# Edge-count phase: edge buffers moved into the count-log region, five-deep one-hot buffering with a delayed window add, and the count transpose feed split between VectorE and ScalarE

A Trainium2 kernel in raw Bass, reviewed for correctness before it was run.

## The reference

~~~python
import numpy as np
import jax
import jax.numpy as jnp
def _softmax(x, axis=-1):
    return jax.nn.softmax(x, axis=axis)
def _gelu(x):
    return jax.nn.gelu(x, approximate=True)
def _silu(x):
    return jax.nn.silu(x)
def _sigmoid(x):
    return jax.nn.sigmoid(x)
def _layernorm(x, axis=-1, eps=1e-05):
    m = jnp.mean(x, axis=axis, keepdims=True)
    v = jnp.var(x, axis=axis, keepdims=True)
    return (x - m) / jnp.sqrt(v + eps)
def _scatter_add(tgt, idx, src, axis=0):
    return tgt.at[idx].add(src)
def _segment_sum(src, seg, n):
    return jax.ops.segment_sum(src, seg, n)
kernel_name = 'mk_gnn_resnorm_d2_gnn_r8_5178b4'
def setup_inputs(seed: int=0):
    np.random.seed(seed)
    _w = jnp.asarray
    def _rec_inputs():
        import jax
        import jax.numpy as jnp
        _gk = jax.random.key(seed)
        x = -0.000364 + 1 * jax.random.normal(jax.random.fold_in(_gk, 1), (1250, 768), jnp.float32)
        _s = jax.random.randint(jax.random.fold_in(_gk, 2), (10000,), 0, 1250, jnp.int32)
        _d = jax.random.randint(jax.random.fold_in(_gk, 3), (10000,), 0, 1250, jnp.int32)
        _loop = jnp.arange(1250, dtype=jnp.int32)
        src = jnp.concatenate([_s, _d, _loop])
        dst = jnp.concatenate([_d, _s, _loop])
        _o = jnp.argsort(dst, stable=True)
        src = src[_o]
        dst = dst[_o]
        return (x, src, dst)
    x, src, dst = _rec_inputs()
    def _L0_gnn_setup():
        import jax, jax.numpy as jnp
        import numpy as np
        N = 2500
        DEG = 16
        E = N * DEG
        H = 12
        DIN = 64
        DOUT = 64
        NEG_SLOPE = 0.2
        key = jax.random.key(seed)
        k_h, k_src, k_w, k_al, k_ar, k_wr = jax.random.split(key, 6)
        std = 1.414 * np.sqrt(2.0 / (DIN + DOUT))
        h = jax.random.normal(k_h, (N, H * DIN), dtype=jnp.float32)
        src = jax.random.randint(k_src, (E,), 0, N, dtype=jnp.int64)
        dst = jnp.repeat(jnp.arange(N, dtype=jnp.int64), DEG)
        W = jax.random.normal(k_w, (DOUT, DIN), dtype=jnp.float32) * std
        attn_l = jax.random.normal(k_al, (1, H, DOUT), dtype=jnp.float32) * std
        attn_r = jax.random.normal(k_ar, (1, H, DOUT), dtype=jnp.float32) * std
        W_res = jax.random.normal(k_wr, (DOUT, DIN), dtype=jnp.float32) * std
        return {'h': h, 'src': src, 'dst': dst, 'W': W, 'attn_l': attn_l, 'attn_r': attn_r, 'W_res': W_res}
    _L0_gnn_all = _L0_gnn_setup()
    _L0_gnn_in = {k: v for k, v in _L0_gnn_all.items() if k in ('W', 'attn_l', 'attn_r', 'W_res')}
    del _L0_gnn_all
    def _L1_gnn_setup():
        import jax, jax.numpy as jnp
        import numpy as np
        N_NODES = 2500
        N_EDGES = 20000
        IN_DIM = 768
        HID = 256
        HEADS = 4
        OUT_DIM = 768
        LN_EPS = 1e-05
        def _add_self_loops(edge_index, n):
            loop = jnp.arange(n, dtype=edge_index.dtype)
            return jnp.concatenate([edge_index, jnp.stack([loop, loop])], axis=1)
        def gat_conv(x, edge_index, W, a_src, a_dst, bias, heads, out_ch, concat):
            n = x.shape[0]
            ei = _add_self_loops(edge_index, n)
            src, dst = (ei[0], ei[1])
            xl = (x @ W).reshape(n, heads, out_ch)
            alpha_src = jnp.einsum('nhc,hc->nh', xl, a_src)
            alpha_dst = jnp.einsum('nhc,hc->nh', xl, a_dst)
            e = jax.nn.leaky_relu(alpha_src[src] + alpha_dst[dst], 0.2)
            m = jax.ops.segment_max(e, dst, num_segments=n)
            e = jnp.exp(e - m[dst])
            s = jax.ops.segment_sum(e, dst, num_segments=n)
            alpha = e / (s[dst] + 1e-16)
            msg = xl[src] * alpha[:, :, None]
            out = jax.ops.segment_sum(msg, dst, num_segments=n)
            out = out.reshape(n, heads * out_ch) if concat else out.mean(axis=1)
            return out + bias
        def layer_norm(x, g, b):
            mu = jnp.mean(x, axis=-1, keepdims=True)
            var = jnp.var(x, axis=-1, keepdims=True)
            return (x - mu) * jax.lax.rsqrt(var + LN_EPS) * g + b
        key = jax.random.key(seed)
        ks = jax.random.split(key, 16)
        s = 0.02
        HC = HID * HEADS
        return {'x': jax.random.normal(ks[0], (N_NODES, IN_DIM), jnp.float32), 'edge_index': jax.random.randint(ks[1], (2, N_EDGES), 0, N_NODES, jnp.int64 if jax.config.jax_enable_x64 else jnp.int32), 'W1': jax.random.normal(ks[2], (IN_DIM, HC), jnp.float32) * s, 'a_src1': jax.random.normal(ks[3], (HEADS, HID), jnp.float32) * s, 'a_dst1': jax.random.normal(ks[4], (HEADS, HID), jnp.float32) * s, 'b1': jnp.zeros((HC,), jnp.float32), 'g1': jnp.ones((HC,), jnp.float32), 'be1': jnp.zeros((HC,), jnp.float32), 'Wr1': jax.random.normal(ks[5], (IN_DIM, HC), jnp.float32) * s, 'br1': jnp.zeros((HC,), jnp.float32), 'W2': jax.random.normal(ks[6], (HC, OUT_DIM), jnp.float32) * s, 'a_src2': jax.random.normal(ks[7], (1, OUT_DIM), jnp.float32) * s, 'a_dst2': jax.random.normal(ks[8], (1, OUT_DIM), jnp.float32) * s, 'b2': jnp.zeros((OUT_DIM,), jnp.float32), 'g2': jnp.ones((OUT_DIM,), jnp.float32), 'be2': jnp.zeros((OUT_DIM,), jnp.float32), 'Wr2': jax.random.normal(ks[9], (HC, OUT_DIM), jnp.float32) * s, 'br2': jnp.zeros((OUT_DIM,), jnp.float32)}
    _L1_gnn_all = _L1_gnn_setup()
    _L1_gnn_in = {k: v for k, v in _L1_gnn_all.items() if k in ('W1', 'a_src1', 'a_dst1', 'b1', 'g1', 'be1', 'Wr1', 'br1', 'W2', 'a_src2', 'a_dst2', 'b2', 'g2', 'be2', 'Wr2', 'br2')}
    del _L1_gnn_all
    return {'x': x, 'src': src, 'dst': dst, 'L0_gnn_W': _L0_gnn_in['W'], 'L0_gnn_attn_l': _L0_gnn_in['attn_l'], 'L0_gnn_attn_r': _L0_gnn_in['attn_r'], 'L0_gnn_W_res': _L0_gnn_in['W_res'], 'L1_gnn_W1': _L1_gnn_in['W1'], 'L1_gnn_a_src1': _L1_gnn_in['a_src1'], 'L1_gnn_a_dst1': _L1_gnn_in['a_dst1'], 'L1_gnn_b1': _L1_gnn_in['b1'], 'L1_gnn_g1': _L1_gnn_in['g1'], 'L1_gnn_be1': _L1_gnn_in['be1'], 'L1_gnn_Wr1': _L1_gnn_in['Wr1'], 'L1_gnn_br1': _L1_gnn_in['br1'], 'L1_gnn_W2': _L1_gnn_in['W2'], 'L1_gnn_a_src2': _L1_gnn_in['a_src2'], 'L1_gnn_a_dst2': _L1_gnn_in['a_dst2'], 'L1_gnn_b2': _L1_gnn_in['b2'], 'L1_gnn_g2': _L1_gnn_in['g2'], 'L1_gnn_be2': _L1_gnn_in['be2'], 'L1_gnn_Wr2': _L1_gnn_in['Wr2'], 'L1_gnn_br2': _L1_gnn_in['br2']}
def reference(x, src, dst, L0_gnn_W, L0_gnn_attn_l, L0_gnn_attn_r, L0_gnn_W_res, L1_gnn_W1, L1_gnn_a_src1, L1_gnn_a_dst1, L1_gnn_b1, L1_gnn_g1, L1_gnn_be1, L1_gnn_Wr1, L1_gnn_br1, L1_gnn_W2, L1_gnn_a_src2, L1_gnn_a_dst2, L1_gnn_b2, L1_gnn_g2, L1_gnn_be2, L1_gnn_Wr2, L1_gnn_br2):
    import jax
    import jax.numpy as jnp
    def _L0_gnn_ref(h, src, dst, W, attn_l, attn_r, W_res):
        import jax, jax.numpy as jnp
        import numpy as np
        N = 2500
        DEG = 16
        E = N * DEG
        H = 12
        DIN = 64
        DOUT = 64
        NEG_SLOPE = 0.2
        n = h.shape[0]
        hv = h.reshape(n, H, DIN)
        ft = jnp.einsum('nhd,od->nho', hv, W)
        a1 = jnp.sum(ft * attn_l, axis=-1)
        a2 = jnp.sum(ft * attn_r, axis=-1)
        e = jax.nn.leaky_relu(a1[src] + a2[dst], negative_slope=NEG_SLOPE)
        m = jax.ops.segment_max(e, dst, num_segments=n)
        m = jnp.where(jnp.isfinite(m), m, 0.0)
        w = jnp.exp(e - m[dst])
        denom = jax.ops.segment_sum(w, dst, num_segments=n)
        alpha = w / jnp.maximum(denom[dst], 1e-16)
        msg = alpha[:, :, None] * ft[src]
        agg = jax.ops.segment_sum(msg, dst, num_segments=n)
        res = jnp.einsum('nhd,od->nho', hv, W_res)
        out = jax.nn.relu((agg + res).reshape(n, H * DOUT))
        return out
    def _L1_gnn_ref(x, edge_index, W1, a_src1, a_dst1, b1, g1, be1, Wr1, br1, W2, a_src2, a_dst2, b2, g2, be2, Wr2, br2):
        import jax, jax.numpy as jnp
        import numpy as np
        N_NODES = 2500
        N_EDGES = 20000
        IN_DIM = 768
        HID = 256
        HEADS = 4
        OUT_DIM = 768
        LN_EPS = 1e-05
        def _add_self_loops(edge_index, n):
            loop = jnp.arange(n, dtype=edge_index.dtype)
            return jnp.concatenate([edge_index, jnp.stack([loop, loop])], axis=1)
        def gat_conv(x, edge_index, W, a_src, a_dst, bias, heads, out_ch, concat):
            n = x.shape[0]
            ei = _add_self_loops(edge_index, n)
            src, dst = (ei[0], ei[1])
            xl = (x @ W).reshape(n, heads, out_ch)
            alpha_src = jnp.einsum('nhc,hc->nh', xl, a_src)
            alpha_dst = jnp.einsum('nhc,hc->nh', xl, a_dst)
            e = jax.nn.leaky_relu(alpha_src[src] + alpha_dst[dst], 0.2)
            m = jax.ops.segment_max(e, dst, num_segments=n)
            e = jnp.exp(e - m[dst])
            s = jax.ops.segment_sum(e, dst, num_segments=n)
            alpha = e / (s[dst] + 1e-16)
            msg = xl[src] * alpha[:, :, None]
            out = jax.ops.segment_sum(msg, dst, num_segments=n)
            out = out.reshape(n, heads * out_ch) if concat else out.mean(axis=1)
            return out + bias
        def layer_norm(x, g, b):
            mu = jnp.mean(x, axis=-1, keepdims=True)
            var = jnp.var(x, axis=-1, keepdims=True)
            return (x - mu) * jax.lax.rsqrt(var + LN_EPS) * g + b
        h0 = x
        h = gat_conv(x, edge_index, W1, a_src1, a_dst1, b1, HEADS, HID, True)
        h = layer_norm(h, g1, be1)
        h = jax.nn.relu(h)
        h = h + (h0 @ Wr1 + br1)
        h1 = h
        h = gat_conv(h, edge_index, W2, a_src2, a_dst2, b2, 1, OUT_DIM, False)
        h = layer_norm(h, g2, be2)
        h = h + (h1 @ Wr2 + br2)
        return h
    edge_index = jnp.stack([src, dst])
    x = _layernorm(x + _L0_gnn_ref(x, src, dst, L0_gnn_W, L0_gnn_attn_l, L0_gnn_attn_r, L0_gnn_W_res), axis=-1)
    x = _layernorm(x + _L1_gnn_ref(x, edge_index, L1_gnn_W1, L1_gnn_a_src1, L1_gnn_a_dst1, L1_gnn_b1, L1_gnn_g1, L1_gnn_be1, L1_gnn_Wr1, L1_gnn_br1, L1_gnn_W2, L1_gnn_a_src2, L1_gnn_a_dst2, L1_gnn_b2, L1_gnn_g2, L1_gnn_be2, L1_gnn_Wr2, L1_gnn_br2), axis=-1)
    return x
_drawn_inputs = setup_inputs
def setup_inputs(seed=0):
    import zlib
    import numpy as np
    out = dict(_drawn_inputs(seed))
    spreads = {'L1_gnn_b1': (0.0, 0.1),
     'L1_gnn_g1': (1.0, 0.2),
     'L1_gnn_be1': (0.0, 0.1),
     'L1_gnn_br1': (0.0, 0.1),
     'L1_gnn_b2': (0.0, 0.1),
     'L1_gnn_g2': (1.0, 0.2),
     'L1_gnn_be2': (0.0, 0.1),
     'L1_gnn_br2': (0.0, 0.1)}
    factors = {}
    for name, (base, spread) in spreads.items():
        noise = np.random.default_rng([zlib.crc32(name.encode()), seed]).standard_normal(out[name].shape)
        drawn = base * np.exp(spread * noise) if base else spread * noise
        out[name] = jnp.asarray(drawn.astype(out[name].dtype))
    for name, factor in factors.items():
        out[name] = (out[name] * factor).astype(out[name].dtype)
    return out
~~~

## The kernel before

This version passed the check below.

Parts that the change does not touch are left out, as marked.

~~~python
from contextlib import ExitStack
import concourse.bass as bass
from concourse import mybir
F32 = mybir.dt.float32
BF16 = mybir.dt.bfloat16
F16 = mybir.dt.float16
I32 = mybir.dt.int32
U16 = mybir.dt.uint16
ALU = mybir.AluOpType
ACT = mybir.ActivationFunctionType
AX = mybir.AxisListType.X
P = 128
BANK = 512
NO_EDGE_FACTOR = 1.0e29
MAX_FLOOR = -1.0e29
SLOPE = 0.2
LN_EPS = 1e-5
LN_TINY = 2.0 ** -60
class Counter:
    def __init__(self, handle):
        self.handle = handle
        self.value = 0
    def now(self):
        return self, self.value
class Queue:
    def __init__(self):
        self.steps = []
        self.reached = {}
    def after(self, *events):
        for event in events:
# ... lines 31 to 33 left out
            if self.reached.get(counter, 0) < value:
                self.reached[counter] = value
                self.steps.append(lambda e, c=counter, v=value: e.wait_ge(c.handle, v))
        return self
    def run(self, step, counter=None, by=1):
        if counter is None:
            self.steps.append(step)
            return None
        counter.value += by
        self.steps.append(lambda e: step(e).then_inc(counter.handle, by))
        return counter.now()
    def play(self, engine):
        for step in self.steps:
            step(engine)
def gnn_kernel(nc, x, src, dst, W0, attn_l, attn_r, Wres, W1, a_src1, a_dst1, b1, g1, be1, Wr1, br1,
               W2, a_src2, a_dst2, b2, g2, be2, Wr2, br2, out):
    N, D = x.shape
    E = src.shape[0]
    C0 = W0.shape[0]
    H0 = D // C0
    H1, C1 = a_src1.shape
    HC = H1 * C1
    NT = (N + P - 1) // P
    KT = D // P
    KH = HC // P
    EP = 125
    ET = E // EP
    assert EP * ET == E and ET % 2 == 0 and 2 * C0 == P and HC == 2 * BANK
    rows = [min(P, N - i * P) for i in range(NT)]
    pieces = [(c, min(BANK, N - c)) for c in range(0, N, BANK)]
    units = [range(0, 4), range(4, 7), range(7, 10)]
    RING = 8
    GT = 5
    GROUPS = ET // GT
    WIN = 64
    assert GROUPS * GT == ET and GROUPS % 2 == 0 and NT % 2 == 0 and (NT // 2) * WIN <= BANK
    x1_dram = nc.dram_tensor("x1_spill", (N, D), F32, kind="Internal").ap()
    base_dram = nc.dram_tensor("base_spill", (N, D), F32, kind="Internal").ap()
    with ExitStack() as ctx:
        def sbuf(name, free, dt=F32, parts=P):
            return ctx.enter_context(nc.sbuf_tensor(name, [parts] + list(free), dt))
        def counter(name):
            return Counter(ctx.enter_context(nc.semaphore(name)))
        LC = sbuf("LC", [NT, N])
        LC2 = LC[:, :, :].rearrange("p a b -> p (a b)")
        R1 = sbuf("R1", [10240])
        R2 = sbuf("R2", [10240])
        R3 = sbuf("R3", [2 * NT * D])
        rowbuf = sbuf("rowbuf", [2, N])
        colbuf = sbuf("colbuf", [3, BANK])
        ident = sbuf("ident", [P])
        off_diag = sbuf("off_diag", [P])
        att = sbuf("att", [NT, 2 * H0])
        diag_count = sbuf("diag_count", [NT])
        diag_ln = sbuf("diag_ln", [NT])
        row_max = sbuf("row_max", [RING])
        stats = sbuf("stats", [2, 12])
        moments = sbuf("moments", [NT, 2])
# ... lines 92 to 94 left out
        recip = sbuf("recip", [8])
        psum = ctx.enter_context(nc.psum_tensor("psum", [P, 8, BANK], F32))
        banks = [psum[:, b, :] for b in range(8)]
        turn_banks, misc_banks, acc_banks = banks[0:2], banks[2:4], banks[4:8]
        def view(region, start, shape, dt=F32, parts=P):
            n = 1
            for s in shape:
                n *= s
            words = n if dt == F32 or dt == I32 else n // 2
            ap = region[0:parts, start:start + words]
            if dt != F32:
                ap = ap.bitcast(dt)
            if len(shape) == 2:
                ap = ap.rearrange("p (a b) -> p a b", a=shape[0])
            if len(shape) == 3:
                ap = ap.rearrange("p (a b c) -> p a b c", a=shape[0], b=shape[1])
            return ap
        CT = view(R1, 0, [NT, N], U16)
        at = NT * N // 2
        turned = [view(R1, at + b * NT * P, [NT, P]) for b in range(2)]
        iota_h = view(R1, at, [N], F16)
        at += N // 2
        hot_full = [view(R1, at + b * (N // 2), [N], BF16, EP) for b in range(2)]
        at += N
        hot_part = [view(R1, at + b * P, [2 * P], BF16, EP) for b in range(2)]
        at += 2 * P
        zeros = view(R1, at, [BANK], BF16, EP)
        at += BANK // 2
        src_f, dst_f, dst_rel = (view(R1, at + k * ET, [ET], F32, EP) for k in range(3))
        at += 3 * ET
        base_all = view(R1, at, [GROUPS], F32, EP)
        base_i = view(R1, at + GROUPS, [GROUPS + 1], I32, 1)
        at += 2 * GROUPS + 1
        base_row = view(R1, at, [2 * GROUPS], F32, 1)
        at += 2 * GROUPS
        group_ends = view(R1, at, [2], F32, GROUPS)
        assert at + 2 <= RING * N and 2 * NT * P + NT * N // 2 <= RING * N
        edge_rows = [(0, P), (P, ET - P)]
        edges_i = [view(LC2, k * EP, [EP], I32) for k in range(4)]
        edges_f = [view(LC2, (4 + k) * EP, [EP], F32) for k in range(4)]
        groups_i = view(LC2, 8 * EP, [GT * EP], I32, GROUPS)
        groups_f = view(LC2, (8 + GT) * EP, [GT * EP], F32, GROUPS)
        iota_i = view(LC2, (8 + 2 * GT) * EP, [N], I32)
        x_in = view(R2, 0, [NT, D])
        xT = view(R3, 0, [KT, N])
        ft = view(R2, 0, [NT, H0, C0 + 1])
        acc0 = view(R3, NT * D, [NT, D])
        W0_twice = view(R2, NT * D, [2, C0], F32, C0)
        Wres_twice = view(R2, NT * D + P, [2, C0], F32, C0)
        attn_in = view(R2, NT * D + 2 * P, [C0], F32, 2 * H0)
        attnT = view(R2, NT * D + 3 * P, [2 * H0], F32, C0)
        ring = view(R1, 0, [RING, N])
        x0 = view(R3, 0, [NT, D])
        aggT = [view(R3, b * BANK, [BANK], F32, C0 + 1) for b in range(2)]
        q = {n: Queue() for n in ("sync", "pe", "act", "dve", "pool")}
        sync, pe, act, dve, pool = (q[n] for n in ("sync", "pe", "act", "dve", "pool"))
        def load(name, dst_ap, src_ap, *waits):
            c = counter("dma_" + name)
            sync.after(*waits)
            return sync.run(lambda e: e.dma_start(dst_ap, src_ap), c, 16)
        def rows_in(name, tile_ap, dram, *waits):
            full = (NT - 1) * P
            a = load(name + "_full", tile_ap[:, 0:NT - 1, :],
                     dram[0:full, :].rearrange("(t p) d -> p t d", p=P), *waits)
            b = load(name + "_last", tile_ap[0:rows[-1], NT - 1, :], dram[full:N, :])
            return a, b
        def spread(vec, parts=P):
            return vec.partition_broadcast(parts)
        ev_edges = []
        for k, ids in enumerate((dst, src)):
            for r, (t0, n) in enumerate(edge_rows):
                ev_edges.append(load(f"edges_{k}_{r}", edges_i[2 * k + r][0:n, :],
                                     ids[t0 * EP:(t0 + n) * EP].rearrange("(t p) -> t p", p=EP)))
        ev_groups = load("dst_groups", groups_i, dst.rearrange("(g e) -> g e", g=GROUPS))
        ev_w = [load("w0a", W0_twice[:, 0, :], W0), load("w0b", W0_twice[:, 1, :], W0),
                load("wra", Wres_twice[:, 0, :], Wres), load("wrb", Wres_twice[:, 1, :], Wres),
# ... lines 171 to 173 left out
        c_pool = counter("pool_done")
        pool.run(lambda e: e.iota(iota_i, [[1, N]], base=0, channel_multiplier=0), c_const)
        pool.run(lambda e: e.memset(ident[:, :], 0.0), c_const)
        pool.run(lambda e: e.memset(off_diag[:, :], 1.0), c_const)
        ev = pool.run(lambda e: e.memset(zeros, 0.0), c_const)
        pool.after(ev)
        pool.run(lambda e: e.affine_select(out=ident[:, :], in_=ident[:, :], compare_op=ALU.not_equal, fill=1.0,
                                           base=0, pattern=[[-1, P]], channel_multiplier=1), c_const)
        pool.run(lambda e: e.affine_select(out=off_diag[:, :], in_=off_diag[:, :], compare_op=ALU.not_equal,
                                           fill=0.0, base=0, pattern=[[-1, P]], channel_multiplier=1), c_const)
        pool.run(lambda e: e.memset(minus_half[:, :], -0.5), c_const)
        pool.run(lambda e: e.memset(att[:, :, :], 0.0), c_const)
        pool.run(lambda e: e.memset(row_max[:, :], 0.0), c_const)
        ev_CT0 = pool.run(lambda e: e.memset(R1[:, 0:NT * N // 2], 0.0), counter("counts_zero"))
        ev_const = pool.run(lambda e: e.memset(tiny[:, :], LN_TINY), c_const)
        c_dve = counter("dve_done")
        c_act = counter("act_done")
        c_pe = counter("pe_done")
        dve.after(ev_const, *ev_edges, ev_groups)
        dve.run(lambda e: e.tensor_copy(groups_f, groups_i), c_dve)
        for k in range(4):
            n = edge_rows[k % 2][1]
            ev = dve.run(lambda e, k=k, n=n: e.tensor_copy(edges_f[k][0:n, :], edges_i[k][0:n, :]), c_dve)
        ev_edges_f = ev
        dve.after(ev)
        dve.run(lambda e: e.tensor_copy(iota_h, iota_i), c_dve)
        dve.run(lambda e: e.tensor_reduce(group_ends[:, 0:1], groups_f, AX, ALU.min), c_dve)
        ev = dve.run(lambda e: e.tensor_reduce(group_ends[:, 1:2], groups_f, AX, ALU.max), c_dve)
        dve.after(ev)
        ev = dve.run(lambda e: e.tensor_scalar(group_ends[:, 0:1], group_ends[:, 0:1], float(N - WIN), None, ALU.min),
                     c_dve)
        dve.after(ev)
        ev_ends = dve.run(lambda e: e.tensor_tensor(group_ends[:, 1:2], group_ends[:, 1:2], group_ends[:, 0:1],
                                                    ALU.subtract), c_dve)
        pe.after(ev_const, ev_edges_f)
        for k in range(2):
            for r, (t0, n) in enumerate(edge_rows):
                pe.run(lambda e, k=k, r=r, t0=t0, n=n: e.transpose(
                    banks[k][0:EP, t0:t0 + n], edges_f[2 * k + r][0:n, :], ident[0:n, 0:n]))
        pe.after(ev_ends)
        pe.run(lambda e: e.transpose(banks[2][0:1, 0:GROUPS], group_ends[:, 0:1], ident[0:GROUPS, 0:GROUPS]))
        pe.run(lambda e: e.transpose(banks[2][0:1, P:P + GROUPS], group_ends[:, 1:2], ident[0:GROUPS, 0:GROUPS]))
        ev = pe.run(lambda e: e.matmul(banks[4][0:EP, 0:GROUPS], group_ends[:, 0:1].to_broadcast([GROUPS, EP]),
                                       ident[0:GROUPS, 0:GROUPS], start=True, stop=True), c_pe)
        dve.after(ev)
        dve.run(lambda e: e.tensor_copy(base_i[:, 0:GROUPS], banks[2][0:1, 0:GROUPS]), c_dve)
        ev = dve.run(lambda e: e.tensor_reduce(base_row[:, 0:1], banks[2][0:1, P:P + GROUPS], AX, ALU.max), c_dve)
        dve.after(ev)
        ev_span = dve.run(lambda e: e.tensor_copy(base_i[:, GROUPS:GROUPS + 1], base_row[:, 0:1]), c_dve)
        dve.run(lambda e: e.tensor_copy(dst_f, banks[0][0:EP, 0:ET]), c_dve)
        dve.run(lambda e: e.tensor_copy(src_f, banks[1][0:EP, 0:ET]), c_dve)
        ev = dve.run(lambda e: e.tensor_copy(base_all, banks[4][0:EP, 0:GROUPS]), c_dve)
        dve.after(ev)
        ev_rel = dve.run(lambda e: e.tensor_tensor(
            dst_rel.rearrange("p (g t) -> p g t", t=GT), dst_f.rearrange("p (g t) -> p g t", t=GT),
            base_all.unsqueeze(2).to_broadcast([EP, GROUPS, GT]), ALU.subtract), c_dve)
        c_win_hot, c_win_free = counter("win_hot_ready"), counter("win_hot_free")
        c_win_sum, c_win_added = counter("win_sum_ready"), counter("win_sum_added")
        c_all_hot, c_all_free = counter("all_hot_ready"), counter("all_hot_free")
        c_all_sum, c_all_kept = counter("all_sum_ready"), counter("all_sum_kept")
        c_counted = counter("edges_counted")
        win_sum = [psum[:, 4 * b:4 * b + 2, 0:(NT // 2) * WIN] for b in range(2)]
        all_sum = [[banks[0], banks[1], banks[2]], [banks[4], banks[5], banks[6]]]
        span = {}
        def load_span(e):
            e.wait_ge(c_dve.handle, ev_span[1])
            span[e.engine] = e.value_load(base_i[0:1, GROUPS:GROUPS + 1], min_val=0, max_val=N)
        def windows_dve(e):
            with e.Fori(0, GROUPS // 2) as r:
                for half in range(2):
                    for j in range(GT):
                        t = r * (2 * GT) + (half * GT + j)
                        buf = (half * GT + j) % 2
                        e.wait_ge(c_win_free.handle, t + 1)
                        e.tensor_scalar(hot_full[buf], iota_h[0:EP, :], src_f[:, bass.ds(t, 1)], None, ALU.is_equal)
                        e.tensor_scalar(hot_part[buf][:, 0:WIN], iota_h[0:EP, 0:WIN], dst_rel[:, bass.ds(t, 1)],
                                        None, ALU.is_equal).then_inc(c_win_hot.handle, 1)
                    g = r * 2 + half
                    e.wait_ge(c_win_sum.handle, g + 1)
                    base = e.value_load(base_i[0:1, bass.ds(g, 1)], min_val=0, max_val=N - WIN)
                    window = CT[:, :, bass.ds(base, WIN)].rearrange("p (b i) w -> p b i w", b=2)
                    e.wait_ge(c_win_added.handle, g + 2)
                    e.tensor_tensor(window, window, psum_window(half), ALU.add).then_inc(c_win_added.handle, 1)
        def psum_window(half):
            return psum[:, 4 * half:4 * half + 2, 0:(NT // 2) * WIN].rearrange("p b (i w) -> p b i w", w=WIN)
        def all_dve(e):
            for g in range(NT // 2):
                with e.Fori(0, ET // 2) as r:
                    for buf in range(2):
                        e.wait_ge(c_all_free.handle, r * 2 + (g * ET + buf + 1))
                        t = r * 2 + buf
                        e.tensor_scalar(hot_full[buf], iota_h[0:EP, :], dst_f[:, bass.ds(t, 1)], None, ALU.is_equal)
                        e.tensor_scalar(hot_part[buf], iota_h[0:EP, 0:2 * P], src_f[:, bass.ds(t, 1)],
                                        None, ALU.is_equal).then_inc(c_all_hot.handle, 1)
                e.wait_ge(c_all_sum.handle, g + 1)
                for a in range(2):
                    k = 2 * g + a
                    for (c, w), bank in zip(pieces, all_sum[a]):
                        last = e.tensor_copy(CT[0:rows[k], k, c:c + w], bank[0:rows[k], 0:w])
                last.then_inc(c_all_kept.handle, 1)
                e.wait_ge(c_all_hot.handle, (g + 1) * ET)
                e.tensor_scalar(src_f, src_f, float(-2 * P), None, ALU.add).then_inc(c_all_kept.handle, 1)
                e.wait_ge(c_all_kept.handle, 2 * g + 2)
        def dve_counts(e):
            load_span(e)
            with e.If(span[e.engine] < WIN):
                windows_dve(e)
            with e.Else():
                all_dve(e)
        dve.after(ev_rel, ev_CT0)
        dve.steps.append(dve_counts)
        dve.steps.append(lambda e: e.drain().then_inc(c_counted.handle, 1))
        c_counted.value = 1
        ev_counted = c_counted.now()
        def windows_pe(e, g):
            b = g % 2
            halves_ = [psum[:, 4 * b + k, 0:(NT // 2) * WIN] for k in range(2)]
            e.wait_ge(c_win_added.handle, g + 1)
            for half in halves_:
                e.matmul(half, zeros[:, 0:P], zeros[:, 0:(NT // 2) * WIN], start=True, stop=False)
            for j in range(GT):
                t = g * GT + j
                e.wait_ge(c_win_hot.handle, t + 1)
                for i in range(NT):
                    at = (i % (NT // 2)) * WIN
                    last = e.matmul(halves_[i // (NT // 2)][0:rows[i], at:at + WIN],
                                    hot_full[t % 2][:, i * P:i * P + rows[i]], hot_part[t % 2][:, 0:WIN],
                                    start=False, stop=False, skip_group_check=True)
                last.then_inc(c_win_free.handle, 1)
            for half in halves_:
                last = e.matmul(half, zeros[:, 0:P], zeros[:, 0:(NT // 2) * WIN], start=False, stop=True)
            last.then_inc(c_win_sum.handle, 1)
        def all_pe(e):
            def product(buf, g, start, stop):
                last = None
                for a in range(2):
                    k = 2 * g + a
                    for (c, w), bank in zip(pieces, all_sum[a]):
                        if buf is None:
                            last = e.matmul(bank[0:rows[k], 0:w], zeros[:, 0:rows[k]], zeros[:, 0:w],
                                            start=start, stop=stop)
                        else:
                            last = e.matmul(bank[0:rows[k], 0:w], hot_part[buf][:, a * P:a * P + rows[k]],
                                            hot_full[buf][:, c:c + w], start=False, stop=False)
                return last
            for g in range(NT // 2):
                if g:
                    e.wait_ge(c_all_kept.handle, 2 * g)
                product(None, g, True, False)
                with e.Fori(0, ET // 2) as r:
                    for buf in range(2):
                        e.wait_ge(c_all_hot.handle, r * 2 + (g * ET + buf + 1))
                        product(buf, g, False, False).then_inc(c_all_free.handle, 1)
                product(None, g, False, True).then_inc(c_all_sum.handle, 1)
        def pe_begin(e):
            load_span(e)
            for c in (c_win_free, c_win_added, c_all_free):
                e.sem_inc(c.handle, 2)
        def pe_segment(e, n):
            with e.If(span[e.engine] < WIN):
                windows_pe(e, 2 * n)
                windows_pe(e, 2 * n + 1)
            if n == GROUPS // 2 - 1:
                with e.Else():
                    all_pe(e)
        pe.after(ev_rel)
        pe.steps.append(pe_begin)
        segments = [0]
        def count_segment():
            n = segments[0]
            if n < GROUPS // 2:
                segments[0] += 1
                pe.steps.append(lambda e: pe_segment(e, n))
        for _ in range(3):
            count_segment()
        side_free = {3: None, 7: None}
        side = [0]
        def side_bank():
            side[0] ^= 1
            return (3, 7)[side[0]]
        rhs = view(rowbuf[:, :, :].rearrange("p a b -> p (a b)"), 0, [KT, 2 * P + 4])
        pe.after(ev_const, *ev_w)
        b_w = side_bank()
        pe.run(lambda e: e.transpose(banks[b_w][0:C0, 0:2 * H0], attn_in, ident[0:2 * H0, 0:2 * H0]))
        pe.run(lambda e: e.transpose(banks[b_w][:, P:P + C0], W0_twice.rearrange("p a b -> p (a b)"), ident[0:C0, 0:C0]))
        ev = pe.run(lambda e: e.transpose(banks[b_w][:, 2 * P:2 * P + C0], Wres_twice.rearrange("p a b -> p (a b)"),
                                          ident[0:C0, 0:C0]), c_pe)
        c_rhs0 = counter("rhs0_zero")
        ev_zero = pool.run(lambda e: e.memset(rhs[:, :, :], 0.0), c_rhs0)
        act.after(ev, ev_zero)
        ev_at = act.run(lambda e: e.copy(attnT, banks[b_w][0:C0, 0:2 * H0]), c_act)
        for k in range(KT):
            for half in range(2):
                ps = slice(half * C0, half * C0 + C0)
                act.run(lambda e, k=k, ps=ps: e.copy(rhs[ps, k, ps.start:ps.stop], banks[b_w][ps, P:P + C0]))
                last = act.run(lambda e, k=k, ps=ps: e.copy(rhs[ps, k, P + ps.start:P + ps.stop],
                                                            banks[b_w][ps, 2 * P:2 * P + C0]), c_act)
        side_free[b_w] = last
        b2_ = side_bank()
        pe.after(ev_at)
        ev = pe.run(lambda e: e.matmul(banks[b2_][:, 0:2 * H0], W0_twice.rearrange("p a b -> p (a b)"), attnT,
                                       start=True, stop=True), c_pe)
        act.after(ev)
        for half in range(2):
            ps = slice(half * C0, half * C0 + C0)
            for side_ in range(2):
                ev_rhs = act.run(lambda e, half=half, ps=ps, s=side_: e.copy(
                    rhs[ps, :, 2 * P + 2 * s + half],
                    banks[b2_][ps, s * H0 + half:(s + 1) * H0:2]), c_act)
        side_free[b2_] = ev_rhs
        pe.after(*ev_x)
        for k in range(KT):
            for c, w in pieces:
# ... lines 387 to 390 left out
                for i in range(c // P, (c + w + P - 1) // P):
                    ev = pe.run(lambda e, b=b, c=c, i=i, k=k: e.transpose(
                        banks[b][:, i * P - c:i * P - c + rows[i]], x_in[0:rows[i], i, k * P:(k + 1) * P],
                        ident[0:rows[i], 0:rows[i]]), c_pe)
                act.after(ev)
                ev_xT = side_free[b] = act.run(lambda e, b=b, c=c, w=w, k=k: e.copy(xT[:, k, c:c + w],
                                                                                    banks[b][:, 0:w]), c_act)
        pool.after(ev_xT)
        ev_ones = pool.run(lambda e: e.memset(ft, 1.0), counter("ft_ones"))
        pe.after(ev_xT, ev_rhs)
        for i in range(NT):
            m = rows[i]
            count_segment()
            for k in range(KT):
                b = side_bank()
                pe.after(side_free[b])
                ev = pe.run(lambda e, b=b, m=m, i=i, k=k: e.matmul(
                    banks[b][0:m, 0:2 * P + 4], xT[:, k, i * P:i * P + m], rhs[:, k, :], start=True, stop=True), c_pe)
                act.after(ev, ev_ones, ev_const)
                act.run(lambda e, b=b, m=m, i=i, k=k: e.copy(
                    ft[0:m, i, 2 * k:2 * k + 2, 0:C0],
                    banks[b][0:m, 0:P].rearrange("p (a b) -> p a b", a=2)))
                act.run(lambda e, b=b, m=m, i=i, k=k: e.copy(acc0[0:m, i, k * P:(k + 1) * P], banks[b][0:m, P:2 * P]))
                ev_ft = side_free[b] = act.run(lambda e, b=b, m=m, i=i, k=k: e.copy(
                    att[0:m, i, :].rearrange("p (s h) -> p s h", s=2)[:, :, 2 * k:2 * k + 2],
                    banks[b][0:m, 2 * P:2 * P + 4].rearrange("p (s h) -> p s h", s=2)), c_act)
        while segments[0] < GROUPS // 2:
            count_segment()
        c_turn = counter("counts_wide")
        turned_free = [None, None]
        count_free = [ev_counted, ev_counted]
        LC_ready = []
        for k in range(NT):
            m = rows[k]
            b = k % 2
            pool.after(ev_counted, turned_free[b])
            for lo, hi, n in ((0, NT - 1, P), (NT - 1, NT, rows[-1])):
                ev = pool.run(lambda e, b=b, k=k, m=m, lo=lo, hi=hi, n=n: e.tensor_copy(
                    turned[b][0:n, lo:hi, 0:m], CT[0:n, lo:hi, k * P:k * P + m]), c_turn)
            pe.after(ev, count_free[b])
            for i in range(NT):
                ev = pe.run(lambda e, b=b, i=i, m=m: e.transpose(
                    banks[4 * b + i // 4][0:m, (i % 4) * P:(i % 4) * P + rows[i]], turned[b][0:rows[i], i, 0:m],
                    ident[0:rows[i], 0:rows[i]]), c_pe)
            turned_free[b] = ev
            act.after(ev)
            count_free[b] = act.run(lambda e, b=b, k=k, m=m: e.activation(
                LC[0:m, k, :], psum[0:m, 4 * b:4 * b + 3, :].rearrange("p a b -> p (a b)")[:, 0:N], ACT.Ln,
                bias=tiny[0:m, :], scale=2.0), c_act)
            dve.after(ev_counted, count_free[b])
            LC_ready.append(dve.run(lambda e, k=k, m=m: e.scalar_tensor_tensor(
                out=LC[0:m, k, :], in0=LC[0:m, k, :], scalar=NO_EDGE_FACTOR, in1=LC[0:m, k, :], op0=ALU.mult,
                op1=ALU.min), c_dve))
            if k:
                dve.after(ev_diag)
            ev_diag = dve.run(lambda e, k=k, m=m: e.tensor_tensor_reduce(
                colbuf[0:m, 0, 0:m], CT[0:m, k, k * P:k * P + m], ident[0:m, 0:m], 1.0, 0.0, ALU.mult, ALU.add,
                diag_count[0:m, k:k + 1]), c_dve)
        ev_counting_over = count_free[0]
        ev_LC = ev_diag
        dve.after(ev_diag)
        ring_free = [None] * RING
        ring_at = [0]
        turn_at = [0]
        turn_free = [count_free[0]] * 2
        col_at = [0]
        acc_free = [count_free[1]] * 4
        misc_at = [0]
        misc_free = [count_free[0], count_free[1]]
        def row_of(col, buf, piece, free_evs):
            c, w = pieces[piece]
            b = misc_at[0] % 2
            misc_at[0] += 1
            pe.after(misc_free[b], *row_ready)
            for i in range(c // P, (c + w + P - 1) // P):
                m = rows[i]
                ev = pe.run(lambda e, i=i, m=m: e.matmul(
                    misc_banks[b][:, i * P - c:i * P - c + m], att[0:m, i, col:col + 1].to_broadcast([m, P]),
                    ident[0:m, 0:m], start=True, stop=True), c_pe)
            dve.after(ev, *free_evs)
            misc_free[b] = dve.run(lambda e: e.tensor_copy(rowbuf[:, buf, c:c + w], misc_banks[b][:, 0:w]), c_dve)
            return misc_free[b]
        def edge_maximum(i, row_buf, row_ev, slot, junk):
            m = rows[i]
            dve.after(row_ev, junk_written[0])
            junk_written[0] = dve.run(lambda e: e.tensor_tensor_reduce(
                junk[0:m, :], rowbuf[0:m, row_buf, :], LC[0:m, i, :], 1.0, MAX_FLOOR, ALU.add, ALU.max,
                row_max[0:m, slot:slot + 1]), c_dve)
        def unit_maxima(tiles, slot, dst_col, net):
            t = row_max[:, slot:slot + len(tiles)]
            a = att[:, tiles[0]:tiles[-1] + 1, dst_col]
            dve.after(junk_written[0])
            ev = dve.run(lambda e: e.tensor_tensor(t, t, a, ALU.add), c_dve)
            dve.after(ev)
            ev = dve.run(lambda e: e.scalar_tensor_tensor(out=t, in0=t, scalar=SLOPE, in1=t, op0=ALU.mult,
                                                          op1=ALU.max), c_dve)
            dve.after(ev)
            return dve.run(lambda e: e.tensor_tensor(t, t, net.att_slope[:, tiles[0]:tiles[-1] + 1, dst_col],
                                                     ALU.subtract), c_dve)
        def scores(i, row_buf, row_ev, dst_col, slot, max_slot, max_ev, net):
# ... lines 491 to 496 left out
            ev = dve.run(lambda e: e.scalar_tensor_tensor(
                out=ring[0:m, slot, :], in0=ring[0:m, slot, :], scalar=row_max[0:m, max_slot:max_slot + 1],
                in1=LC[0:m, i, :], op0=ALU.subtract, op1=ALU.add), c_dve)
            return ev_r, ev
        def columns(s, tiles, slots, col_ap, col_free, bias):
            m = rows[s]
# ... lines 503 to 506 left out
            for (slot, ev_s), i in zip(slots, tiles):
                pe.after(ev_s)
                n = rows[i]
                ev = pe.run(lambda e, slot=slot, n=n, w=w: e.transpose(
                    turn_banks[b][0:m, w:w + n], ring[0:n, slot, s * P:s * P + m], ident[0:n, 0:n]), c_pe)
                w += n
            if s == NT - 1:
# ... lines 514 to 516 left out
            turn_free[b] = act.run(lambda e: e.activation(col_ap[0:m, 0:w], turn_banks[b][0:m, 0:w], ACT.Exp,
                                                          bias=bias), c_act)
            return turn_free[b], w
        class Net:
            def __init__(self, att_slope, att_rest, junk, ring_slots, ready):
                self.att_slope, self.att_rest, self.junk, self.ring_slots = att_slope, att_rest, junk, ring_slots
                self.n = att_slope.shape[2]
                dve.after(*ready)
                self.scaled = None
                self.junk_ready = ready
            def scale_terms(self, ev):
                dve.after(ev)
                dve.run(lambda e: e.tensor_scalar(self.att_slope, att[:, :, 0:self.n], SLOPE, None, ALU.mult), c_dve)
                return dve.run(lambda e: e.tensor_scalar(self.att_rest, att[:, :, 0:self.n], 1.0 - SLOPE, None,
                                                         ALU.mult), c_dve)
        junk_written = [None]
        row_ready = []
        max_free = [None, None]
        def attention(net, heads, row_col, dst_col, begin_head, column, use, finish):
# ... lines 536 to 542 left out
            def beside(old, s):
                h, u = old
                if h + 1 not in heads:
                    return
                if u == 0:
                    begin_head(h + 1, s)
                if u == 1 and s in (1, 4, 7):
                    make_row(h + 1, s // 3)
            for n in range(len(todo) + 1):
                new = todo[n] if n < len(todo) else None
                old = todo[n - 1] if n else None
                plan = []
                if new:
# ... lines 556 to 565 left out
                    def maximum(j, h=h, tiles=tiles, half=half):
                        if j == 0:
                            dve.after(max_free[half // 4])
                        edge_maximum(tiles[j], h % 2, row_evs[h], half + j, net.junk)
                        row_readers[h].append(junk_written[0])
                    def all_maxima(h=h, tiles=tiles, half=half, state=state):
                        state["ev"] = unit_maxima(tiles, half, dst_col(h), net)
                    def score(j, h=h, tiles=tiles, half=half, state=state, new=new):
                        slot = ring_at[0] % net.ring_slots
                        ring_at[0] += 1
                        ev_r, ev = scores(tiles[j], h % 2, row_evs[h], dst_col(h), slot, half + j, state["ev"], net)
                        made[new].append((slot, ev))
                        row_readers[h].append(ev_r)
                        max_free[half // 4] = ev
                    plan = [lambda j=j: maximum(j) for j in range(len(tiles))] + [all_maxima]
# ... lines 581 to 601 left out
        def ring_ready(ev):
            for s in range(RING):
                ring_free[s] = ev
        ring_ready(turned_free[1])
        act.after(ev_LC)
        col_free_after = ev_LC
        dve_last0 = {}
        col_slot = {}
        def column0(unit, s, tiles, slots):
            h, u = unit
            c = col_at[0] % 3
            col_at[0] += 1
            col_slot[unit, s] = c, columns(s, tiles, slots, colbuf[:, c, :], col_free[c],
                                           net0.att_slope[0:rows[s], s, h:h + 1])
        def use0(unit, s, tiles):
            h, u = unit
            if s == 3 and late0:
                late0.pop()()
            c, (ev, w) = col_slot[unit, s]
# ... lines 621 to 626 left out
            col_free[c] = pe.run(lambda e: e.matmul(acc_banks[b][0:C0 + 1, 0:w], ft[0:m, s, h, :],
                                                    colbuf[0:m, c, 0:w], start=(s == 0), stop=(s == NT - 1)), c_pe)
        late0 = []
        def finish0(unit, tiles):
# ... lines 631 to 635 left out
            acc_free[b] = ev
            late0.append(lambda: normalise0(h, b, tiles, ev))
        def normalise0(h, b, tiles, ev):
            ob = acc_banks[2 + b]
            pe.after(ev, acc_free[2 + b])
            at = 0
            for j, i in enumerate(tiles):
                n = rows[i]
                ev = pe.run(lambda e, j=j, n=n, at=at: e.transpose(
                    ob[0:n, j * (C0 + 1):(j + 1) * (C0 + 1)], aggT[b][:, at:at + n], ident[0:C0 + 1, 0:C0 + 1]), c_pe)
                at += n
            agg_free[b] = ev
# ... lines 648 to 695 left out
        c_pool_rstd = counter("rstd")
        def norm_stats(i, ap, width, waits=()):
            m = rows[i]
            half = width // 2
# ... lines 700 to 741 left out
        XL = NT * (C1 + 1)
# ... lines 743 to 1044 left out
_INS = ['x', 'src', 'dst', 'L0_gnn_W', 'L0_gnn_attn_l', 'L0_gnn_attn_r', 'L0_gnn_W_res', 'L1_gnn_W1',
# ... lines 1046 to 1048 left out
def kernel(**inputs):
# ... lines 1050 to 1055 left out
    for name in _INS:
        a = _np.ascontiguousarray(inputs[name])
        arrays[f"in_{name}_dram"] = a
        args.append(nc.dram_tensor(f"in_{name}_dram", a.shape, _mybir.dt.from_np(a.dtype), kind="ExternalInput").ap())
    out = nc.dram_tensor("out_dram", inputs['x'].shape, _mybir.dt.float32, kind="ExternalOutput").ap()
# ... lines 1061 to 1064 left out
~~~

## The change

The change speeds up the construction of the edge-count matrix. Edge-phase buffers move from `R1` into the `LC` region, which makes room for one one-hot buffer per tile of a group (`HOT = GT`). VectorE can then build the next group's one-hots before adding the previous group's window sums. Afterwards the uint16 counts are widened by VectorE and ScalarE, half the tiles each, instead of GpSimd, and the masking of tile `k - 1` is queued behind VectorE's widening copy of tile `k`.

~~~diff
--- before.py
+++ after.py
@@ -109,33 +109,35 @@
             if len(shape) == 3:
                 ap = ap.rearrange("p (a b c) -> p a b c", a=shape[0], b=shape[1])
             return ap
         CT = view(R1, 0, [NT, N], U16)
-        at = NT * N // 2
-        turned = [view(R1, at + b * NT * P, [NT, P]) for b in range(2)]
-        iota_h = view(R1, at, [N], F16)
-        at += N // 2
-        hot_full = [view(R1, at + b * (N // 2), [N], BF16, EP) for b in range(2)]
-        at += N
-        hot_part = [view(R1, at + b * P, [2 * P], BF16, EP) for b in range(2)]
-        at += 2 * P
-        zeros = view(R1, at, [BANK], BF16, EP)
-        at += BANK // 2
-        src_f, dst_f, dst_rel = (view(R1, at + k * ET, [ET], F32, EP) for k in range(3))
-        at += 3 * ET
-        base_all = view(R1, at, [GROUPS], F32, EP)
-        base_i = view(R1, at + GROUPS, [GROUPS + 1], I32, 1)
-        at += 2 * GROUPS + 1
-        base_row = view(R1, at, [2 * GROUPS], F32, 1)
-        at += 2 * GROUPS
-        group_ends = view(R1, at, [2], F32, GROUPS)
-        assert at + 2 <= RING * N and 2 * NT * P + NT * N // 2 <= RING * N
+        turned = [view(R1, NT * N // 2 + b * NT * P, [NT, P]) for b in range(2)]
+        assert NT * N // 2 + 2 * NT * P <= R1.shape[1]
+        edge_at = [0]
+        def edge_view(shape, dt=F32, parts=P):
+            ap = view(LC2, edge_at[0], shape, dt, parts)
+            n = 1
+            for size in shape:
+                n *= size
+            edge_at[0] += n if dt in (F32, I32) else (n + 1) // 2
+            assert edge_at[0] <= NT * N
+            return ap
+        HOT = GT
         edge_rows = [(0, P), (P, ET - P)]
-        edges_i = [view(LC2, k * EP, [EP], I32) for k in range(4)]
-        edges_f = [view(LC2, (4 + k) * EP, [EP], F32) for k in range(4)]
-        groups_i = view(LC2, 8 * EP, [GT * EP], I32, GROUPS)
-        groups_f = view(LC2, (8 + GT) * EP, [GT * EP], F32, GROUPS)
-        iota_i = view(LC2, (8 + 2 * GT) * EP, [N], I32)
+        iota_h = edge_view([N], F16)
+        hot_full = [edge_view([N], BF16, EP) for _ in range(HOT)]
+        hot_part = [edge_view([2 * P], BF16, EP) for _ in range(HOT)]
+        zeros = edge_view([BANK], BF16, EP)
+        src_f, dst_f, dst_rel = (edge_view([ET], F32, EP) for _ in range(3))
+        base_all = edge_view([GROUPS], F32, EP)
+        base_i = edge_view([GROUPS + 1], I32, 1)
+        widest = edge_view([1], F32, 1)
+        group_ends = edge_view([2], F32, GROUPS)
+        iota_i = edge_view([N], I32)
+        edges_i = [edge_view([EP], I32) for _ in range(4)]
+        edges_f = [edge_view([EP]) for _ in range(4)]
+        groups_i = edge_view([GT * EP], I32, GROUPS)
+        groups_f = edge_view([GT * EP], F32, GROUPS)
         x_in = view(R2, 0, [NT, D])
         xT = view(R3, 0, [KT, N])
         ft = view(R2, 0, [NT, H0, C0 + 1])
         acc0 = view(R3, NT * D, [NT, D])
@@ -216,11 +218,11 @@
         ev = pe.run(lambda e: e.matmul(banks[4][0:EP, 0:GROUPS], group_ends[:, 0:1].to_broadcast([GROUPS, EP]),
                                        ident[0:GROUPS, 0:GROUPS], start=True, stop=True), c_pe)
         dve.after(ev)
         dve.run(lambda e: e.tensor_copy(base_i[:, 0:GROUPS], banks[2][0:1, 0:GROUPS]), c_dve)
-        ev = dve.run(lambda e: e.tensor_reduce(base_row[:, 0:1], banks[2][0:1, P:P + GROUPS], AX, ALU.max), c_dve)
+        ev = dve.run(lambda e: e.tensor_reduce(widest, banks[2][0:1, P:P + GROUPS], AX, ALU.max), c_dve)
         dve.after(ev)
-        ev_span = dve.run(lambda e: e.tensor_copy(base_i[:, GROUPS:GROUPS + 1], base_row[:, 0:1]), c_dve)
+        ev_span = dve.run(lambda e: e.tensor_copy(base_i[:, GROUPS:GROUPS + 1], widest), c_dve)
         dve.run(lambda e: e.tensor_copy(dst_f, banks[0][0:EP, 0:ET]), c_dve)
         dve.run(lambda e: e.tensor_copy(src_f, banks[1][0:EP, 0:ET]), c_dve)
         ev = dve.run(lambda e: e.tensor_copy(base_all, banks[4][0:EP, 0:GROUPS]), c_dve)
         dve.after(ev)
@@ -238,23 +240,32 @@
         def load_span(e):
             e.wait_ge(c_dve.handle, ev_span[1])
             span[e.engine] = e.value_load(base_i[0:1, GROUPS:GROUPS + 1], min_val=0, max_val=N)
         def windows_dve(e):
-            with e.Fori(0, GROUPS // 2) as r:
+            def tile(t, j, again):
+                if again:
+                    e.wait_ge(c_win_free.handle, t + (1 - HOT))
+                e.tensor_scalar(hot_full[j], iota_h[0:EP, :], src_f[:, bass.ds(t, 1)], None, ALU.is_equal)
+                e.tensor_scalar(hot_part[j][:, 0:WIN], iota_h[0:EP, 0:WIN], dst_rel[:, bass.ds(t, 1)],
+                                None, ALU.is_equal).then_inc(c_win_hot.handle, 1)
+            def add(g, half):
+                e.wait_ge(c_win_sum.handle, g + 1)
+                base = e.value_load(base_i[0:1, bass.ds(g, 1)], min_val=0, max_val=N - WIN)
+                window = CT[:, :, bass.ds(base, WIN)].rearrange("p (b i) w -> p b i w", b=2)
+                e.wait_ge(c_win_added.handle, g)
+                e.tensor_tensor(window, window, psum_window(half), ALU.add).then_inc(c_win_added.handle, 1)
+            def group(g, half):
+                for j in range(GT):
+                    tile(g * GT + j, j, True)
+                    if j == GT // 2:
+                        add(g + (-1), 1 - half)
+            for j in range(GT):
+                tile(j, j, False)
+            group(1, 1)
+            with e.Fori(1, GROUPS // 2) as r:
                 for half in range(2):
-                    for j in range(GT):
-                        t = r * (2 * GT) + (half * GT + j)
-                        buf = (half * GT + j) % 2
-                        e.wait_ge(c_win_free.handle, t + 1)
-                        e.tensor_scalar(hot_full[buf], iota_h[0:EP, :], src_f[:, bass.ds(t, 1)], None, ALU.is_equal)
-                        e.tensor_scalar(hot_part[buf][:, 0:WIN], iota_h[0:EP, 0:WIN], dst_rel[:, bass.ds(t, 1)],
-                                        None, ALU.is_equal).then_inc(c_win_hot.handle, 1)
-                    g = r * 2 + half
-                    e.wait_ge(c_win_sum.handle, g + 1)
-                    base = e.value_load(base_i[0:1, bass.ds(g, 1)], min_val=0, max_val=N - WIN)
-                    window = CT[:, :, bass.ds(base, WIN)].rearrange("p (b i) w -> p b i w", b=2)
-                    e.wait_ge(c_win_added.handle, g + 2)
-                    e.tensor_tensor(window, window, psum_window(half), ALU.add).then_inc(c_win_added.handle, 1)
+                    group(r * 2 + half, half)
+            add(GROUPS - 1, 1)
         def psum_window(half):
             return psum[:, 4 * half:4 * half + 2, 0:(NT // 2) * WIN].rearrange("p b (i w) -> p b i w", w=WIN)
         def all_dve(e):
             for g in range(NT // 2):
@@ -287,18 +298,19 @@
         ev_counted = c_counted.now()
         def windows_pe(e, g):
             b = g % 2
             halves_ = [psum[:, 4 * b + k, 0:(NT // 2) * WIN] for k in range(2)]
-            e.wait_ge(c_win_added.handle, g + 1)
+            if g >= 2:
+                e.wait_ge(c_win_added.handle, g - 1)
             for half in halves_:
                 e.matmul(half, zeros[:, 0:P], zeros[:, 0:(NT // 2) * WIN], start=True, stop=False)
             for j in range(GT):
                 t = g * GT + j
                 e.wait_ge(c_win_hot.handle, t + 1)
                 for i in range(NT):
                     at = (i % (NT // 2)) * WIN
                     last = e.matmul(halves_[i // (NT // 2)][0:rows[i], at:at + WIN],
-                                    hot_full[t % 2][:, i * P:i * P + rows[i]], hot_part[t % 2][:, 0:WIN],
+                                    hot_full[j][:, i * P:i * P + rows[i]], hot_part[j][:, 0:WIN],
                                     start=False, stop=False, skip_group_check=True)
                 last.then_inc(c_win_free.handle, 1)
             for half in halves_:
                 last = e.matmul(half, zeros[:, 0:P], zeros[:, 0:(NT // 2) * WIN], start=False, stop=True)
@@ -326,10 +338,9 @@
                         product(buf, g, False, False).then_inc(c_all_free.handle, 1)
                 product(None, g, False, True).then_inc(c_all_sum.handle, 1)
         def pe_begin(e):
             load_span(e)
-            for c in (c_win_free, c_win_added, c_all_free):
-                e.sem_inc(c.handle, 2)
+            e.sem_inc(c_all_free.handle, 2)
         def pe_segment(e, n):
             with e.If(span[e.engine] < WIN):
                 windows_pe(e, 2 * n)
                 windows_pe(e, 2 * n + 1)
@@ -415,39 +426,46 @@
                     att[0:m, i, :].rearrange("p (s h) -> p s h", s=2)[:, :, 2 * k:2 * k + 2],
                     banks[b][0:m, 2 * P:2 * P + 4].rearrange("p (s h) -> p s h", s=2)), c_act)
         while segments[0] < GROUPS // 2:
             count_segment()
-        c_turn = counter("counts_wide")
+        c_turn_dve, c_turn_act = counter("counts_turned_dve"), counter("counts_turned_act")
         turned_free = [None, None]
         count_free = [ev_counted, ev_counted]
-        LC_ready = []
+        ev_diag = None
+        half_tiles = NT // 2
+        def mask_tile(k, ev_ln):
+            m = rows[k]
+            dve.after(ev_ln)
+            dve.run(lambda e: e.scalar_tensor_tensor(
+                out=LC[0:m, k, :], in0=LC[0:m, k, :], scalar=NO_EDGE_FACTOR, in1=LC[0:m, k, :], op0=ALU.mult,
+                op1=ALU.min), c_dve)
+            dve.after(ev_diag)
+            return dve.run(lambda e: e.tensor_tensor_reduce(
+                colbuf[0:m, 0, 0:m], CT[0:m, k, k * P:k * P + m], ident[0:m, 0:m], 1.0, 0.0, ALU.mult, ALU.add,
+                diag_count[0:m, k:k + 1]), c_dve)
         for k in range(NT):
             m = rows[k]
             b = k % 2
-            pool.after(ev_counted, turned_free[b])
-            for lo, hi, n in ((0, NT - 1, P), (NT - 1, NT, rows[-1])):
-                ev = pool.run(lambda e, b=b, k=k, m=m, lo=lo, hi=hi, n=n: e.tensor_copy(
-                    turned[b][0:n, lo:hi, 0:m], CT[0:n, lo:hi, k * P:k * P + m]), c_turn)
-            pe.after(ev, count_free[b])
+            dve.after(turned_free[b])
+            act.after(ev_counted, turned_free[b])
+            ev_d = dve.run(lambda e, b=b, k=k, m=m: e.tensor_copy(
+                turned[b][:, 0:half_tiles, 0:m], CT[:, 0:half_tiles, k * P:k * P + m]), c_turn_dve)
+            for lo, hi, n in ((half_tiles, NT - 1, P), (NT - 1, NT, rows[-1])):
+                ev_a = act.run(lambda e, b=b, k=k, m=m, lo=lo, hi=hi, n=n: e.copy(
+                    turned[b][0:n, lo:hi, 0:m], CT[0:n, lo:hi, k * P:k * P + m]), c_turn_act)
+            pe.after(ev_d, ev_a, count_free[b])
             for i in range(NT):
                 ev = pe.run(lambda e, b=b, i=i, m=m: e.transpose(
                     banks[4 * b + i // 4][0:m, (i % 4) * P:(i % 4) * P + rows[i]], turned[b][0:rows[i], i, 0:m],
                     ident[0:rows[i], 0:rows[i]]), c_pe)
             turned_free[b] = ev
+            if k:
+                ev_diag = mask_tile(k - 1, count_free[1 - b])
             act.after(ev)
             count_free[b] = act.run(lambda e, b=b, k=k, m=m: e.activation(
                 LC[0:m, k, :], psum[0:m, 4 * b:4 * b + 3, :].rearrange("p a b -> p (a b)")[:, 0:N], ACT.Ln,
                 bias=tiny[0:m, :], scale=2.0), c_act)
-            dve.after(ev_counted, count_free[b])
-            LC_ready.append(dve.run(lambda e, k=k, m=m: e.scalar_tensor_tensor(
-                out=LC[0:m, k, :], in0=LC[0:m, k, :], scalar=NO_EDGE_FACTOR, in1=LC[0:m, k, :], op0=ALU.mult,
-                op1=ALU.min), c_dve))
-            if k:
-                dve.after(ev_diag)
-            ev_diag = dve.run(lambda e, k=k, m=m: e.tensor_tensor_reduce(
-                colbuf[0:m, 0, 0:m], CT[0:m, k, k * P:k * P + m], ident[0:m, 0:m], 1.0, 0.0, ALU.mult, ALU.add,
-                diag_count[0:m, k:k + 1]), c_dve)
-        ev_counting_over = count_free[0]
+        ev_diag = mask_tile(NT - 1, count_free[(NT - 1) % 2])
         ev_LC = ev_diag
         dve.after(ev_diag)
         ring_free = [None] * RING
         ring_at = [0]
~~~

## The check

The check is the build for the chip, then a run in the instruction-level simulator with its race detector on. The run must end, and the outputs must be finite and agree with the reference within bounds. The ways it can end:

A. it passes
B. a data race: two accesses to the same memory (SBUF, PSUM or DRAM) that nothing orders, a PSUM bank conflict among them
C. a semaphore race: a wait that different increments can meet, or an increment or clear that is not ordered with a wait and can change what the wait sees
D. deadlock or hang: instructions wait on each other for ever, whether the build finds the cycle, the simulator stops, or the run times out
E. NaN or inf turns up in an output or on the way
F. wrong values: finite, but they differ from the reference by more than the check allows
G. a read of memory that was never written or still holds another tile's data, or an access out of bounds
H. the build refuses the kernel: no space, an operand or instruction that the hardware rules do not allow, or a check of the builder such as low-precision accumulation
I. the chip stops the program with an error

## The review, before the run

Sizes: N=1250, NT=10, last tile 98 rows, ET=170, GT=HOT=5, GROUPS=34.

**Layout.** The `edge_view` sizes add up to 8728 words of the 12500 in `LC2`. All are disjoint and start on whole words. `CT` plus both `turned` buffers take 6250+2560=8810 of the 10240 words in `R1`. `turned` no longer aliases any edge buffer.

**One-hot buffers.** VectorE writes and PE reads. Tile t reuses the buffer of tile t-5 and waits `c_win_free >= t + (1 - HOT)`, which is t-4. That is the count after PE finishes tile t-5, because the increment sits on that tile's last matmul. The first five tiles need no wait. PE waits `c_win_hot >= t + 1` and reads `hot_full[j]`, with j equal to t mod 5 on both sides. The removed pre-increments match the new constants. `c_all_free` keeps its 2 for the unchanged fallback path.

**Window sums.** Group g uses banks 0,1 or 4,5 by parity. PE waits `c_win_added >= g - 1` from g=2, which means add g-2 is done. Groups 0 and 1 are covered by `pe.after(ev_rel)`, after all setup reads of those banks. `add(g + (-1), 1 - half)` picks the right parity: group 1 adds 0 from half 0, and the tail adds 33 from half 1. Adds number 1 + 32 + 1 = 34. Side work uses only banks 3 and 7.

**Read-modify-write of `CT`.** Add g waits `c_win_added >= g`, so every earlier add has completed. The first wait is for zero, which holds at once.

**Deadlock.** Add g-1 needs only tiles of group g-1, all queued before it. PE group g needs add g-2, issued during group g-1. In the tail, Ln(k) follows ScalarE's own copies for k, and mask(k-1) needs Ln(k-1), which never depends on mask(k-1). No cycle.

**Loop expressions.** With r in 1..16, t runs from 10 to 169 and g from 2 to 33, so slices stay in bounds and waits stay positive. Multiplying `r * 2 + half` by GT is a new form, but the old code already composed such expressions.

**`LC` reuse.** Ln writes over the edge buffers, base indices and `zeros`. PE's last reads lead to `c_win_sum`, then the last add, the drain and `c_counted`, and `act.after(ev_counted, ...)` precedes the ScalarE work. PE's earlier `value_load` precedes its own signals to ScalarE.

**`turned`.** VectorE writes tiles 0–4. ScalarE writes tiles 5–8 and 98 rows of tile 9. PE waits for both (`pe.after(ev_d, ev_a, count_free[b])`), and both writers wait `turned_free[b]`. The later ring over `CT` waits for the last transposes, which followed all widening copies. `act.after(ev_LC)` covers the diagonal reads.

**Closures and masks.** `mask_tile` has its own `k` and `m`, so no lambda binds late. `ev_diag` starts as None, which `after` already accepted for `turned_free`. The final call uses `count_free[1]`, the Ln of tile 9.

**Numerics.** Counts are small integers, exact through uint16 to fp32 copies on either engine. Rows past the first 98 of the last tile are not read by ScalarE's copies. The first five tiles are full.

**Least trusted place.** VectorE's first widening copy reads `CT` with no semaphore wait. At k=0, `dve.after(turned_free[b])` adds nothing, and the old `dve.after(ev_counted, ...)` is gone. The last add signals `c_win_added`, which VectorE does not wait on afterwards. Only `e.drain().then_inc(c_counted.handle, 1)` stands between writer and reader on this engine. The Trainium skill's PSUM page says a drain waits for the engine to go fully idle, so the read is ordered, provided the race detector gives the drain that meaning. The kernel's habit of waiting even on same-engine rewrites shows why this matters.

A smaller doubt is that `LC_ready`, `ev_counting_over` and `c_turn` vanish, and a use in unshown lines would stop the build. The shown code has none.

Chances: A 0.75, B 0.13, C 0.01, D 0.02, E 0.01, F 0.02, G 0.01, H 0.04, I 0.01.

Forecast: A

## The result

The version passed the check.

## Which parts matter

Each of these was run through the same check:

- the change without its part at lines 291 to 300 (from `e.wait_ge(c_win_added.handle, g + 1)`) of the kernel before: deadlocked ("DeadlockException: Deadlock detected! / simulate(): machine quiescent with 57 timeline(s) still parked — deadlock: /   core 0 I-12499: parked on SemWait { wait: SyncWait { sync_type: semaphore, id: 117, ant_name: Some("act_done"), wait_mode: sem_ge_imm, wait_value: Some(35), wait_reg: None }, receive_overhead_ns: 35 }")
- the change without its part at lines 330 to 331 (from `for c in (c_win_free, c_win_added, c_all_free):`) of the kernel before: failed with a data race ("RaceCondition: Single-core race (core 0) / WRITE(LC) without proper synchronization with prior op WRITE(LC) which is DVE instruction #18, but this WRITE is only synchronized with DVE instructions through #17. / Prior Instruction I-9315 : DVE TensorScalarPtr out=[dt.bfloat16@LC_set+1250:[[25000, 125], [1, 1250]]] in=[dt.float16@LC_set:[[25000, 125], [1, 1250]], dt.float32@LC_set+4646:[[12500, 125], [1, 1]]] op0=AluOpType.is_equal reverse0=False op1=AluOpType.bypass reverse1=False apply_transpose=False is_tensor_scalar_addr=False is_scalar_tensor_tensor=Fa")

## Why

The kernel rests on three semaphore rules and one change of memory layout. N is 1250 and E is 21250, so there are 10 row tiles, 34 groups and 170 edge tiles.

**One-hot buffers.** Tile t rewrites the buffer of tile t-5. `e.wait_ge(c_win_free.handle, t + (1 - HOT))` asks for t-4 increments, which are present once PE has finished tiles 0 to t-5. The first five tiles go without a wait because their buffers are fresh.

The wait also orders VectorE's own two writes, through PE. Tile 5 waits for PE's tile 0, and that waited for `c_win_hot` 1.

The run that kept the old increments of two shows this. Tile 5 waits for 1, which the increments already meet. The prior write in the message goes to LC element 1250 at two bytes, or word 625, where `hot_full[0]` begins. Its scalar is at word 4646, the first column of `src_f`, so it is tile 0. Seventeen VectorE instructions come before it, ending in `dst_rel`, hence "only synchronized with DVE instructions through #17". The later write is not printed; the next write of `hot_full[0]` in code order is tile 5.

**Window sums.** PE waits for `c_win_added` g-1 from group 2 on, and then add g-2 has read the banks of that parity. Add g waits for `c_win_sum` g+1, and for `c_win_added` g before it updates `CT`.

**Progress.** In VectorE's code come five tiles, then tiles 5, 6 and 7, and only then add 0. PE's first group must therefore start before any add. The run with the old PE part breaks this. PE stands at the head of group 0, at `e.wait_ge(c_win_added.handle, g + 1)`, before its first `c_win_free` increment. VectorE stands at tile 5, before add 0. PE waits for add 0 and VectorE waits for PE's tile 0.

The printed waiter on `act_done` 35 lies downstream. In the code shown, ScalarE's increments are 1 + 12 + 4 + 18 = 35 up to `ev_xT`. `pool.after(ev_xT)` asks for that value, and ScalarE cannot supply it while PE stands still.

**Moved buffers.** The edge buffers end at word 8728 of 12500 in `LC2`, and the tool's 4646 agrees with this layout. Ln later overwrites them. The last add waits for PE's closing matmuls; then come the drain, `c_counted` and `act.after(ev_counted, turned_free[b])`. With that wait gone, ScalarE could copy unfinished counts. Not run.

**Split widening.** PE waits for both writers with `pe.after(ev_d, ev_a, count_free[b])`, and both writers wait for `turned_free[b]`. Leaving one event out would let PE transpose half-written tiles. Not run.

**What stays open.** VectorE's first widening copy reads `CT` without a semaphore wait after the last add; the drain is the only ordering visible in the code. The pass accepts it, and the race above shows that the detector does compare two VectorE writes. No run removes the drain, so whether the detector credits it or something at the end of the branch is not isolated. The race message shows `hot_full` built from `src_f`, so the check's input takes the window branch. The pass therefore says little of `all_dve` and `all_pe`. No run measures the speed.

## On a chip

The order between the last `CT` update and VectorE's first widening copy rests on the explicit drain; the Trainium skill's PSUM page says that a drain waits for the engine to go fully idle, and no chip run is shown. The fallback branch for a span of `WIN` or more is another open point, which rests on the code and on the race message placing this input in the window branch.

## The review in hindsight

The forecast was right. The deciding step was recounting each semaphore against the changed constants: "The removed pre-increments match the new constants", together with the t-4 and g-1 readings of the waits. The two runs with a part left out fail at exactly these couplings.

Its least trusted place, the drain before the first widening copy, did not fail. It remains the thinnest ordering in the changed code, and the chance put on B there was reasonable.

One real gap is in the deadlock paragraph. "Add g-1 needs only tiles of group g-1, all queued before it" leaves out that add g-1 also sits behind three tiles of group g, each with its own `c_win_free` wait. The cycle in the first left-out run closes through such a wait. The argument should have added that PE's group g-1 needs no add later than g-3 and no one-hots later than those of group g-1, all of which come earlier on VectorE, so those waits are met. The conclusion does not change.

The one-hot paragraph explains the wait as protecting PE's reads. It does not say that the same wait orders VectorE's own successive writes, which is what the race detector reported.

## What to carry to other kernels

When a pipeline gets deeper, recompute the first-use increments and every wait constant on both engines together: a leftover increment of two gave a race, and a leftover PE wait gave a deadlock. Check progress by listing in code order what each engine must pass before its first increment, including the buffer-free waits placed ahead of a delayed step. A buffer-free wait may also be what orders one engine's own earlier write with its later one, so check that pair too.
